# A change to a kernel

A Trainium2 kernel in Tile for eight cores. Each change is traced through the code before it is run; then its result is given, and at the end why.

## The inputs

From the reference program:

~~~python
kernel_name = 'mk_adj_resnorm_d2_adj_r2_b72ab8'
_drawn_inputs = setup_float32
def setup_float32(seed: int=0):
    np.random.seed(seed)
    _w = jnp.asarray
    def _rec_inputs():
        import jax
        import jax.numpy as jnp
        _gk = jax.random.key(0)
        x = -0.0002928 + 1 * jax.random.normal(jax.random.fold_in(_gk, 1), (128, 128, 256), jnp.float32)
        _a = jax.random.bernoulli(jax.random.fold_in(_gk, 2), 0.0625, (128, 128, 128))
        _a = jnp.logical_or(_a, jnp.swapaxes(_a, -1, -2))
        _a = jnp.logical_or(_a, jnp.eye(128, dtype=bool))
        _af = _a.astype(jnp.float32)
        _af = _af * jax.random.uniform(jax.random.fold_in(_gk, 3), (128, 128, 128), jnp.float32, 0.05, 1)
        adj = _af
        return (x, adj)
    x, adj = _rec_inputs()
    def _L0_gnn_setup():
        import jax, jax.numpy as jnp
        import numpy as np
        B, N, DIN, DOUT, K = (4, 1024, 256, 256, 3)
        key = jax.random.key(0)
        ks = jax.random.split(key, 8)
        X = jax.random.normal(ks[0], (B, N, DIN), dtype=jnp.float32)
        A = jax.random.uniform(ks[1], (B, N, N), dtype=jnp.float32)
        Wv = jax.random.normal(ks[2], (DIN, DOUT), dtype=jnp.float32) * 0.02
        bv = jax.random.normal(ks[3], (DOUT,), dtype=jnp.float32) * 0.02
        aw = jax.random.normal(ks[4], (2 * DOUT, 1), dtype=jnp.float32) * 0.05
        ab = jax.random.normal(ks[5], (1,), dtype=jnp.float32) * 0.05
        Wk = jax.random.normal(ks[6], (K, DIN, DOUT), dtype=jnp.float32) * 0.02
        bk = jax.random.normal(ks[7], (K, DOUT), dtype=jnp.float32) * 0.02
        return {'X': X, 'A': A, 'Wv': Wv, 'bv': bv, 'aw': aw, 'ab': ab, 'Wk': Wk, 'bk': bk}
    _L0_gnn_all = _L0_gnn_setup()
    _L0_gnn_in = {k: v for k, v in _L0_gnn_all.items() if k in ('Wv', 'bv', 'aw', 'ab', 'Wk', 'bk')}
    del _L0_gnn_all
    def _L1_gnn_setup():
        import jax, jax.numpy as jnp
        import numpy as np
        EPS = 1e-06
        key = jax.random.key(0)
        k1, k2, k3 = jax.random.split(key, 3)
        B, N, F, O = (8, 2048, 256, 256)
        x = jax.random.normal(k1, (B, N, F), dtype=jnp.float32)
        adj = jax.random.uniform(k2, (B, N, N), dtype=jnp.float32)
        W = jax.random.normal(k3, (O, 2 * F), dtype=jnp.float32) * (1.0 / np.sqrt(2 * F))
        return {'x': x, 'adj': adj, 'W': W}
    _L1_gnn_all = _L1_gnn_setup()
    _L1_gnn_in = {k: v for k, v in _L1_gnn_all.items() if k in ('W',)}
    del _L1_gnn_all
    return {'x': x, 'adj': adj, 'L0_gnn_Wv': _L0_gnn_in['Wv'], 'L0_gnn_bv': _L0_gnn_in['bv'], 'L0_gnn_aw': _L0_gnn_in['aw'], 'L0_gnn_ab': _L0_gnn_in['ab'], 'L0_gnn_Wk': _L0_gnn_in['Wk'], 'L0_gnn_bk': _L0_gnn_in['bk'], 'L1_gnn_W': _L1_gnn_in['W']}
def setup_float32(seed=0):
    import zlib
    import numpy as np
    out = dict(_drawn_inputs(seed))
    spreads = {}
    factors = {'L0_gnn_Wv': 4.412, 'L0_gnn_bv': 23.531, 'L0_gnn_aw': 4.499}
    for name, (base, spread) in spreads.items():
        noise = np.random.default_rng([zlib.crc32(name.encode()), seed]).standard_normal(out[name].shape)
        drawn = base * np.exp(spread * noise) if base else spread * noise
        out[name] = jnp.asarray(drawn.astype(out[name].dtype))
    for name, factor in factors.items():
        out[name] = (out[name] * factor).astype(out[name].dtype)
    return out
def setup_inputs():
    return {k: jnp.asarray(v).astype(jnp.bfloat16) for k, v in setup_float32(0).items()}
~~~

## The kernel

This version passes the check below.

~~~python
import concourse.bass as bass
from concourse import mybir
from concourse.libnrt import (
    PhysicalAddress,
    get_dma_mask_from_physical,
    logical_to_physical_core_id,
)
AF = mybir.ActivationFunctionType
OP = mybir.AluOpType
BF = mybir.dt.bfloat16
FP = mybir.dt.float32
ENG = mybir.EngineType
NB = 16
NP = NB // 2
NG = NB // 4
D = 256
N = 128
EPS_HI = 0x8D / 2.0**47
ORDER = """
w.0 w.1 w.2 w.3 w.4 w.5 w.6 w.7 w.8 w.9 w.10 w.11 w.12 xp.0 vt w.13 xc.0 vc w.14 v xp.1 vb tz.0.2 dg.0 te.0.2
qa.0 dd.0 p2.0 da.1 da.0 bb ha.0 bc tm.0.2 tz.4.4 xc.1 p2c.0 tz.8.4 te.4.4 ta.0.2 p2.2 te.8.4 tm.4.4 p2.4 ta.4.4
ts.0.2 p2.3 tl.0.2 p2c.2 xb.2 tm.8.4 ts.4.4 ti.0.2 qa.2 p2c.3 tl.4.4 tn.0.2 p2c.4 ti.4.4 xb.0 qb.0 tn.4.4 qa.3
qc.0 dg.1 ta.8.4 xb.3 qb.3 dd.1 hb.0 qc.3 qb.2 r.0 ts.8.4 xb.4 ha.3 qc.2 tl.8.4 ra.0 hb.3 ti.8.4 xb.5 rs.0
tz.12.4 r.3 rr.0 ha.2 tn.8.4 te.12.4 ra.3 p2.5 yd.0 y0.0 hb.2 y1.0 da.2 a0.0 p2c.5 rs.3 qa.4 ac0.0 r.2 qb.4 rr.3
a1.0 tm.12.4 ha.4 qc.4 ra.2 ta.12.4 o0.0 ac1.0 yd.3 rs.2 hb.4 o1.0 y1.3 rr.2 y0.3 a1.3 r.4 z.0 ts.12.4 a0.3 yd.2
tz.2.2 ra.4 za.0 ac0.3 y1.2 qa.5 ac1.3 zs.0 o0.3 te.2.2 y0.2 o1.3 ze.0 rs.4 zr.0 a1.2 tl.12.4 n1.0 qb.5 rr.4
n0.0 p2.7 z.3 qc.5 a0.2 yd.4 zs.3 ha.5 ac0.2 sd.0 hb.5 y0.4 p2c.7 da.3 ti.12.4 ze.3 r.5 o0.2 ac1.2 a0.4 y1.4
zr.3 ra.5 o1.2 tn.12.4 ac0.4 qa.7 n1.3 z.2 n0.3 qb.7 tm.2.2 sd.3 a1.4 rs.5 qc.7 ha.7 ta.2.2 za.2 rr.5 hb.7 zs.2
ac1.4 o0.4 r.7 yd.5 ze.2 o1.4 y0.5 zr.2 y1.5 a0.5 ra.7 n1.2 a1.5 n0.2 ac0.5 ts.2.2 p2.6 rs.7 ac1.5 o0.5 z.4 rr.7
sd.2 o1.5 p2c.6 tl.2.2 zs.4 ti.2.2 qa.6 z.5 yd.7 ze.4 y0.7 qb.6 zr.4 yb.7 za.5 ha.6 qc.6 n1.4 n0.4 zs.5 a0.7
hb.6 tn.2.2 ac0.7 p2.1 ze.5 sd.4 r.6 zr.5 qa.1 p2c.1 n1.5 rs.6 o0.7 y1.7 qb.1 n0.5 rr.6 ha.1 z0.7 qc.1 sd.5 yd.6
zs0.7 a1.7 y0.6 hb.1 y1.6 ac1.7 zg0.7 r.1 a1.6 a0.6 ac1.6 o1.7 ze0.7 rs.1 zr0.7 ac0.6 z1.7 rr.1 o0.6 nb0.7 zs1.7
n0.7 yd.1 o1.6 zg1.7 yb.1 y0.1 sd0.7 y1.1 ze1.7 z0.6 a0.1 zr1.7 a1.1 zs0.6 ac0.1 n1.7 zg0.6 ac1.1 z1.6 sd1.7
o0.1 ze0.6 zs1.6 zr0.6 o1.1 zg1.6 n0.6 ze1.6 z.1 sd0.6 zr1.6 nb1.6 zs.1 n1.6 sd1.6 ze.1 zr.1 n0.1 n1.1 sd.1
""".split()
ALPHA_ON_DVE = {0, 4, 8}
SPLIT = {6, 7}
RES_ON_POOL = {0, 2, 4, 5}
Z_BY_ACT = {0, 2, 5}
R_BY_ACT = {7}
BIAS_BY_MAX = {0, 2, 3, 4, 5}
XB_ON_DVE = set()
RA_ON_DVE = {0, 2, 7}
ZA_ON_DVE = {0, 2, 5}
P2_ON_DVE = {0}
Q_ON_DVE = set()
AD_ON_DVE = {1}
RR_BY_ACT = set()
ZR_BY_ACT = {14}
XT_ON_DVE = {1}
N_ON_ACT = {13, 14}
Y_ON_ACT = {1, 7}
BC_ON_ACT = True
YA_ON_DVE = set()
def input_shard_spec():
    b = ("core_a", "core_b", "hbm")
    return {"x": (b, None, None), "adj": (b, None, None)}
def kernel(tc, ins, outs):
    nc = tc.nc
    x, adj, out = ins["x"], ins["adj"], outs[0]
    Wv, bv, aw, ab = ins["L0_gnn_Wv"], ins["L0_gnn_bv"], ins["L0_gnn_aw"], ins["L0_gnn_ab"]
    Wk, bk, W1 = ins["L0_gnn_Wk"], ins["L0_gnn_bk"], ins["L1_gnn_W"]
    with (
        tc.sbuf_pool(name="const", bufs=1) as cp,
        tc.sbuf_pool(name="work", bufs=6) as wp,
        tc.psum_pool(name="pt", bufs=2) as pt,
        tc.psum_pool(name="pm", bufs=6) as pm,
    ):
        chunks = [c for p in range(NP) for c in ([(p, 0, 1), (p, 1, 1)] if p in SPLIT else [(p, 0, 2)])]
        stage = {c: cp.tile([N, 8, c[2], D], BF, name=f"stage{c[0]}{c[1]}") for c in chunks}
        res = {c: cp.tile([N, c[2], D], BF, name=f"res{c[0]}{c[1]}") for c in chunks}
        xT = cp.tile([N, 2, NB * N], BF, name="xT")
        xn = cp.tile([N, NB, D], BF, name="xn")
        ajT = cp.tile([N, NB, N], BF, name="ajT")
        adT = cp.tile([N, NB + 1, N], BF, name="adT")
        wk = cp.tile([N, 3, 2, D], BF, name="wk")
        wvT = cp.tile([N, 2, D], BF, name="wvT")
        w1T = cp.tile([N, 4, D], BF, name="w1T")
        bks = cp.tile([N, D], BF, name="bks")
        rows = cp.tile([6, N], BF, name="rows")
        abb = cp.tile([N, 1], BF, name="abb")
        ones = cp.tile([N, N], BF, name="ones")
        tT = cp.tile([N, NB, N], BF, name="tT")
        eps5 = cp.tile([N, 1], FP, name="eps5")
        eps12 = cp.tile([1, 2, N], BF, name="eps12")
        mhalf = cp.tile([N, 2], FP, name="mhalf")
        xflat = x.rearrange("b n d -> (b n) d")
        aflat = adj.rearrange("b i j -> (b i) j")
        xr = x.rearrange("b n d -> n b d")
        nc.vector.memset(ones[:], 1.0)
        nc.vector.memset(bks[:], 0.0)
        nc.vector.memset(eps5[:], 1e-5)
        nc.vector.memset(eps12[:, 0, :], EPS_HI)
        nc.vector.memset(eps12[:, 1, :], 1e-12 - EPS_HI)
        nc.vector.memset(mhalf[:], -0.5)
        def ld_xT(q, b0, nb):
            rs = slice(b0 * N, (b0 + nb) * N)
            q.dma_start_transpose(out=xT[:, :, rs], in_=xflat[rs, :])
        def ld_aT(b0, nb):
            nc.sync.dma_start_transpose(out=ajT[:, b0:b0 + nb, :], in_=aflat[b0 * N:(b0 + nb) * N, :])
        nc.scalar.dma_start(out=xn[:, 0:2, :], in_=xr[:, 0:2, :])
        nc.sync.dma_start_transpose(out=wvT[:], in_=Wv[:, :])
        nc.gpsimd.dma_start(out=rows[0:4, :], in_=aw.rearrange("(k o) u -> k (o u)", k=4))
        nc.gpsimd.dma_start(out=rows[4:6, :], in_=bv.rearrange("(k o) -> k o", k=2))
        nc.scalar.dma_start(out=xn[:, 2:4, :], in_=xr[:, 2:4, :])
        wkr = Wk.rearrange("k (c p) o -> p k c o", p=N)
        nc.scalar.preload_act_table_set("natural_log_exp_and_others")
        nc.scalar.dma_start(out=wk[:, 1:3, :, :], in_=wkr[:, 1:3, :, :])
        nc.scalar.dma_start(out=wk[:, 0:1, :, :], in_=wkr[:, 0:1, :, :])
        nc.gpsimd.dma_start(out=abb[:], in_=ab[:].partition_broadcast(N))
        nc.gpsimd.dma_start(out=bks[0:3, :], in_=bk[:, :])
        ld_aT(0, 8)
        ld_xT(nc.sync, 4, 4)
        ld_xT(nc.sync, 8, 4)
        ld_xT(nc.sync, 12, 4)
        ld_aT(8, 8)
        nc.sync.dma_start(out=xn[:, 4:8, :], in_=xr[:, 4:8, :])
        nc.sync.dma_start_transpose(out=w1T[:], in_=W1[:, :])
        nc.sync.dma_start(out=xn[:, 8:16, :], in_=xr[:, 8:16, :])
        idt = adT[:, 0, :]
        nc.gpsimd.affine_select(
            out=idt, in_=ones[:], pattern=[[-1, N]], compare_op=OP.is_equal, fill=0.0, base=0, channel_multiplier=1
        )
        cols = cp.tile([N, 6], BF, name="cols")
        vb = cp.tile([N, 4], BF, name="vb")
        bsum = cp.tile([N, D], BF, name="bsum")
        nbsum = cp.tile([N, D], BF, name="nbsum")
        cst = cp.tile([N, 1], FP, name="cst")
        cst2 = cp.tile([N, 1], FP, name="cst2")
        deg = cp.tile([N, NB], FP, name="deg")
        rdeg = cp.tile([N, NB, 1], FP, name="rdeg")
        epsd = cp.tile([N, NB], FP, name="epsd")
        T = {}
        def f_w(k):
            if k == 0:
                T["w"] = pm.tile([N, D], FP, name="wps", tag="pm")
            nc.tensor.matmul(T["w"][:], lhsT=ones[:], rhs=ones[:, 0:1].broadcast_to([N, D]), start=True, stop=True)
        def f_xp(k):
            T["xp", k] = pm.tile([N, 2, 2 * N], BF, name="xps", tag="pm")
            for c in range(2):
                for u in range(2):
                    nc.tensor.transpose(
                        T["xp", k][:, c, u * N:(u + 1) * N], xn[:, 2 * k + u, c * N:(c + 1) * N], idt
                    )
        def f_xc(k):
            dst = xT[:, :, 2 * k * N:(2 * k + 2) * N]
            (nc.vector.tensor_copy if k in XT_ON_DVE else nc.scalar.copy)(dst, T["xp", k][:])
        def f_vt():
            T["rows"] = pt.tile([N, 6], BF, name="rowps", tag="pt")
            nc.tensor.transpose(T["rows"][:], rows[:], idt[0:6, 0:6])
        def f_vc():
            nc.vector.tensor_copy(cols[:], T["rows"][:])
        def f_v():
            T["v"] = pt.tile([N, 5], FP, name="vps", tag="pt")
            for k in range(2):
                for c in range(2):
                    for h in range(2):
                        nc.tensor.matmul(
                            T["v"][:, 2 * k + c:2 * k + c + 1], lhsT=wvT[:, h, c * N:(c + 1) * N],
                            rhs=cols[:, 2 * k + h:2 * k + h + 1], start=(h == 0), stop=(h == 1),
                        )
            for i in range(4):
                nc.tensor.matmul(
                    T["v"][:, 4:5], lhsT=cols[:, 4 + i % 2:5 + i % 2].broadcast_to([N, N]), rhs=cols[:, i:i + 1],
                    start=(i == 0), stop=(i == 3),
                )
        def f_vb():
            nc.vector.tensor_copy(vb[:], T["v"][:, 0:4])
            nc.vector.tensor_tensor(out=cst[:], in0=T["v"][:, 4:5], in1=abb[:], op=OP.add)
            nc.vector.tensor_scalar(out=cst2[:], in0=cst[:], scalar1=0.2, scalar2=None, op0=OP.mult)
        def vrep(k, c):
            return vb[:, 2 * k + c:2 * k + c + 1].broadcast_to([N, N])
        def f_tz(b0, nb):
            z = T["z", b0] = pt.tile([N, nb, N], FP, name="zps", tag="pt")
            for c in range(2):
                nc.tensor.matmul(z[:], lhsT=vrep(1, c), rhs=xT[:, c, b0 * N:(b0 + nb) * N], start=(c == 0), stop=False)
            for b in range(nb):
                for c in range(2):
                    nc.tensor.matmul(z[:, b, :], lhsT=xT[:, c, (b0 + b) * N:(b0 + b + 1) * N], rhs=vrep(0, c),
                                     start=False, stop=(b == nb - 1 and c == 1))
        def f_te(b0, nb):
            T["e2", b0] = wp.tile([N, nb, N], BF, name="e2")
            nc.scalar.activation(T["e2", b0][:], T["z", b0][:], AF.Exp, bias=cst2[:], scale=0.2)
            T["e1", b0] = wp.tile([N, nb, N], BF, name="e1")
            nc.scalar.activation(T["e1", b0][:], T["z", b0][:], AF.Exp, bias=cst[:])
        def f_tm(b0, nb):
            T["e", b0] = wp.tile([N, nb, N], BF, name="e")
            nc.vector.tensor_tensor(out=T["e", b0][:], in0=T["e1", b0][:], in1=T["e2", b0][:], op=OP.max)
        def f_ta(b0, nb):
            T["al", b0] = wp.tile([N, nb, N], BF, name="al")
            eng = nc.vector if b0 in ALPHA_ON_DVE else nc.gpsimd
            eng.tensor_tensor(out=T["al", b0][:], in0=T["e", b0][:], in1=ajT[:, b0:b0 + nb, :], op=OP.mult)
        def f_ts(b0, nb):
            T["rs", b0] = pt.tile([N, nb], FP, name="sps", tag="pt")
            rs = T["rs", b0]
            for k in range(2):
                nc.tensor.matmul(rs[:], lhsT=eps12[:, k, :], rhs=ones[0:1, 0:nb], start=(k == 0), stop=False)
            for b in range(nb):
                nc.tensor.matmul(
                    rs[:, b:b + 1], lhsT=T["al", b0][:, b, :], rhs=ones[:, 0:1], start=False, stop=(b == nb - 1)
                )
        def f_tl(b0, nb):
            T["rc", b0] = wp.tile([N, nb], BF, name="rc")
            with nc.allow_low_precision("the transition matrix is kept in bf16"):
                nc.vector.reciprocal(out=T["rc", b0][:], in_=T["rs", b0][:])
        def f_ti(b0, nb):
            T["ri", b0] = pt.tile([N, nb, N], FP, name="rps", tag="pt")
            for b in range(nb):
                nc.tensor.matmul(
                    T["ri", b0][:, b, :], lhsT=T["rc", b0][:, b:b + 1].broadcast_to([N, N]), rhs=idt,
                    start=True, stop=True,
                )
        def f_tn(b0, nb):
            nc.vector.tensor_tensor(out=tT[:, b0:b0 + nb, :], in0=T["al", b0][:], in1=T["ri", b0][:], op=OP.mult)
        def f_dg(h):
            T["d", h] = pt.tile([N, NB // 2], FP, name="dps", tag="pt")
            for b in range(NB // 2):
                nc.tensor.matmul(
                    T["d", h][:, b:b + 1], lhsT=ajT[:, NB // 2 * h + b, :], rhs=ones[:, 0:1], start=True, stop=True
                )
        def f_dd(h):
            hs = slice(NB // 2 * h, NB // 2 * (h + 1))
            nc.vector.tensor_scalar(out=deg[:, hs], in0=T["d", h][:], scalar1=1e-6, scalar2=None, op0=OP.max)
            nc.vector.reciprocal(out=rdeg[:, hs, 0], in_=deg[:, hs])
            nc.vector.scalar_tensor_tensor(
                out=epsd[:, hs], in0=deg[:, hs], scalar=1e-5, in1=deg[:, hs], op0=OP.mult, op1=OP.mult
            )
        def f_da(g):
            gs = slice(4 * g, 4 * g + 4)
            (nc.vector if g in AD_ON_DVE else nc.gpsimd).tensor_tensor(
                out=adT[:, 4 * g + 1:4 * g + 5, :], in0=ajT[:, gs, :],
                in1=rdeg[:, gs, :].broadcast_to([N, 4, N]), op=OP.mult,
            )
        def f_bb():
            T["bb"] = pt.tile([N, D], FP, name="bps", tag="pt")
            nc.tensor.matmul(T["bb"][:], lhsT=ones[:], rhs=bks[:], start=True, stop=True)
        def f_bc():
            if BC_ON_ACT:
                nc.scalar.copy(bsum[:], T["bb"][:])
                nc.scalar.activation(nbsum[:], T["bb"][:], AF.Copy, scale=-1.0)
                return
            nc.vector.tensor_copy(bsum[:], T["bb"][:])
            nc.vector.tensor_scalar(out=nbsum[:], in0=bsum[:], scalar1=-1.0, scalar2=None, op0=OP.mult)
        def f_xb(p):
            t = T["xb", p] = wp.tile([N, 2, D], BF, name="xb", bufs=8)
            eng = nc.vector if p in XB_ON_DVE else nc.gpsimd
            eng.tensor_tensor(out=t[:], in0=xn[:, 2 * p:2 * p + 2, :], in1=bsum[:, None, :].broadcast_to([N, 2, D]), op=OP.add)
        def xw(ps, p, k, started):
            for u in range(2):
                b = 2 * p + u
                for c in range(2):
                    nc.tensor.matmul(ps[:, u, :], lhsT=xT[:, c, b * N:(b + 1) * N], rhs=wk[:, k, c, :],
                                     start=not started, stop=False)
                    started = True
        def tx(ps, p, src):
            for u in range(2):
                nc.tensor.matmul(ps[:, u, :], lhsT=tT[:, 2 * p + u, :], rhs=src[:, u, :], start=False, stop=(u == 1))
        def f_p2(p):
            ps = T["p2", p] = pm.tile([N, 2, D], FP, name="p2ps", tag="pm")
            for u in range(2):
                b = 2 * p + u
                for c in range(2):
                    nc.tensor.matmul(ps[:, u, :], lhsT=xT[:, c, b * N:(b + 1) * N], rhs=wk[:, 2, c, :],
                                     start=(c == 0), stop=(c == 1))
        def f_p2c(p):
            t = wp.tile([N, 2, D], BF, name="p2", bufs=8)
            (nc.vector.tensor_copy if p in P2_ON_DVE else nc.scalar.copy)(t[:], T["p2", p][:])
            T["p2", p] = t
        def f_qa(p):
            T["q", p] = pm.tile([N, 2, D], FP, name="qps", tag="pm")
            xw(T["q", p], p, 1, False)
        def f_qb(p):
            tx(T["q", p], p, T["p2", p])
        def f_qc(p):
            t = wp.tile([N, 2, D], BF, name="q")
            (nc.vector.tensor_copy if p in Q_ON_DVE else nc.scalar.copy)(t[:], T["q", p][:])
            T["q", p] = t
        def f_ha(p):
            T["h", p] = pm.tile([N, 2, D], FP, name="hps", tag="pm")
            by_max = p in BIAS_BY_MAX
            if not by_max:
                nc.tensor.matmul(
                    T["h", p][:], lhsT=ones[:], rhs=bks[:, None, :].broadcast_to([N, 2, D]), start=True, stop=False
                )
            xw(T["h", p], p, 0, not by_max)
        def f_hb(p):
            tx(T["h", p], p, T["q", p])
        def relu_add(key, src, other, n, pool):
            t = T[key] = wp.tile([N, n, D], BF, name=key[0])
            if pool:
                T["relu", key] = wp.tile([N, n, D], BF, name="relu")
                nc.scalar.activation(T["relu", key][:], src, AF.Relu)
            else:
                nc.vector.scalar_tensor_tensor(out=t[:], in0=src, scalar=0.0, in1=other, op0=OP.max, op1=OP.add)
        def f_r(p):
            if p in BIAS_BY_MAX:
                T["r", p] = wp.tile([N, 2, D], BF, name="r")
                T["relu", ("r", p)] = wp.tile([N, 2, D], BF, name="relu")
                nc.vector.tensor_tensor(
                    out=T["relu", ("r", p)][:], in0=T["h", p][:], in1=nbsum[:, None, :].broadcast_to([N, 2, D]), op=OP.max
                )
            else:
                relu_add(("r", p), T["h", p][:], xn[:, 2 * p:2 * p + 2, :], 2, p in R_BY_ACT)
        def f_ra(p):
            eng = nc.vector if p in RA_ON_DVE else nc.gpsimd
            other = T["xb", p][:] if p in BIAS_BY_MAX else xn[:, 2 * p:2 * p + 2, :]
            eng.tensor_tensor(out=T["r", p][:], in0=T["relu", ("r", p)][:], in1=other, op=OP.add)
        def stats(src, n):
            st = wp.tile([N, 2, 3], FP, name="st")
            nc.vector.bn_stats(
                out=st[:].rearrange("p u s -> p (u s)"), in_=src.rearrange("p u d -> p d u") if n == 2 else src[:, 0, :]
            )
            return st
        def apply(eng, dst, src, m, rstd, u):
            eng.tensor_scalar(
                out=dst[:, u, :], in0=src[:, u, :], scalar1=m[:, u, 1:2], scalar2=rstd[:, u:u + 1],
                op0=OP.subtract, op1=OP.mult,
            )
        def shift(m, rstd, n):
            t = wp.tile([N, n], FP, name="shift")
            nc.vector.scalar_tensor_tensor(
                out=t[:], in0=m[:, 0:n, 1], scalar=-1.0, in1=rstd[:, 0:n], op0=OP.mult, op1=OP.mult
            )
            return t
        def apply_act(dst, src, sh, rstd, u):
            nc.scalar.activation(dst[:, u, :], src[:, u, :], AF.Identity, bias=sh[:, u:u + 1], scale=rstd[:, u:u + 1])
        def f_rs(p):
            m = T["rm", p] = stats(T["r", p][:], 2)
            if p in RR_BY_ACT:
                T["rr", p] = wp.tile([N, 2], FP, name="rr")
                nc.vector.tensor_scalar(
                    out=T["rr", p][:], in0=m[:, :, 2], scalar1=1.0 / D, scalar2=1e-5, op0=OP.mult, op1=OP.add
                )
        def f_rr(p):
            if p in RR_BY_ACT:
                nc.gpsimd.tensor_tensor(out=T["rr", p][:], in0=T["rr", p][:], in1=mhalf[:], op=OP.pow)
                return
            t = T["rr", p] = wp.tile([N, 2], FP, name="rr")
            nc.scalar.activation(t[:], T["rm", p][:, :, 2], AF.Ln, bias=eps5[:], scale=1.0 / D)
            nc.scalar.activation(t[:], t[:], AF.Exp, scale=-0.5)
        def f_yd(p):
            t = T["rr", p]
            nc.vector.tensor_tensor(out=t[:], in0=t[:], in1=deg[:, 2 * p:2 * p + 2], op=OP.mult)
            T["y", p] = wp.tile([N, 2, D], BF, name="y")
        def f_y0(p):
            apply(nc.vector, T["y", p], T["r", p], T["rm", p], T["rr", p], 0)
        def f_yb(p):
            T["yb", p] = shift(T["rm", p], T["rr", p], 2)
        def f_y1(p):
            if p in Y_ON_ACT:
                apply_act(T["y", p], T["r", p], T["yb", p], T["rr", p], 1)
                return
            apply(nc.vector, T["y", p], T["r", p], T["rm", p], T["rr", p], 1)
        def f_a(u, p):
            b = 2 * p + u
            ps = T["a", p, u] = pm.tile([N, 2, 2, N], FP, name="yps", tag="pm")
            for c in range(2):
                nc.tensor.matmul(ps[:, c, :, :], lhsT=T["y", p][:, u, c * N:(c + 1) * N],
                                 rhs=adT[:, 0:b + 2:b + 1, :], start=True, stop=True)
        def f_ac(u, p):
            t = wp.tile([N, 2, 2, N], BF, name="ya", bufs=8)
            (nc.vector.tensor_copy if 2 * p + u in YA_ON_DVE else nc.scalar.copy)(t[:], T["a", p, u][:])
            T["a", p, u] = t
        def f_o(u, p):
            if p in SPLIT:
                ps = T["o", p, u] = pm.tile([N, 1, D], FP, name="ops", tag="pm")
                dst = ps[:, 0, :]
            else:
                if u == 0:
                    T["o", p] = pm.tile([N, 2, D], FP, name="ops", tag="pm")
                dst = T["o", p][:, u, :]
            for i in range(4):
                nc.tensor.matmul(dst, lhsT=T["a", p, u][:, i % 2, i // 2, :], rhs=w1T[:, i, :],
                                 start=(i == 0), stop=(i == 3))
        def f_z(u, p):
            key, n, u0 = ("z", p, u), (2 if u is None else 1), (u or 0)
            src = T["o", p] if u is None else T["o", p, u]
            relu_add(key, src[:], T["y", p][:, u0:u0 + n, :], n, p in Z_BY_ACT)
        def f_za(u, p):
            key = ("z", p, u)
            (nc.vector if p in ZA_ON_DVE else nc.gpsimd).tensor_tensor(out=T[key][:], in0=T["relu", key][:], in1=T["y", p][:], op=OP.add)
        def f_zs(u, p):
            T["zm", p, u] = stats(T["z", p, u][:], 2 if u is None else 1)
        def f_zg(u, p):
            st = T["zm", p, u]
            m = T["zm", p, u] = wp.tile([N, 1, 3], FP, name="mv")
            nc.vector.bn_aggr(out=m[:, 0, 1:3], in_=st[:].rearrange("p u s -> p (u s)"))
        def f_ze(u, p):
            n, b = (2 if u is None else 1), 2 * p + (u or 0)
            T["zr", p, u] = wp.tile([N, n], FP, name="zr")
            nc.vector.scalar_tensor_tensor(
                out=T["zr", p, u][:], in0=T["zm", p, u][:, 0:n, 2], scalar=1.0 / D if n == 2 else 1.0,
                in1=epsd[:, b:b + n], op0=OP.mult, op1=OP.add,
            )
        def f_zr(u, p):
            t = T["zr", p, u]
            if 2 * p + (u or 0) in ZR_BY_ACT:
                nc.gpsimd.tensor_tensor(out=t[:], in0=t[:], in1=mhalf[:, 0:(2 if u is None else 1)], op=OP.pow)
                return
            nc.scalar.activation(t[:], t[:], AF.Ln)
            nc.scalar.activation(t[:], t[:], AF.Exp, scale=-0.5)
        def f_nb(u, p):
            T["nb", p, u] = shift(T["zm", p, u], T["zr", p, u], 2 if u is None else 1)
        def f_n(u, p):
            key, c, i = ((p, u), (p, u, 1), 0) if p in SPLIT else ((p, None), (p, 0, 2), u)
            if 2 * p + u in N_ON_ACT:
                apply_act(res[c], T[("z", *key)], T[("nb", *key)], T[("zr", *key)], i)
                return
            eng = nc.gpsimd if u == 1 and p in RES_ON_POOL else nc.vector
            apply(eng, res[c], T[("z", *key)], T[("zm", *key)], T[("zr", *key)], i)
        ov = out.rearrange("(r b) n d -> n r b d", r=8)
        sent = []
        def f_sd(u, p):
            c = (p, u or 0, 2 if u is None else 1)
            b, n, sem = 2 * p + c[1], c[2], cc.sems[len(sent)]
            for arm in tc.SwitchCoreId([ENG.Pool, ENG.SP], n=256):
                rank = arm.logical % 8
                if rank == 0:
                    if not sent:
                        cc.wait_entry_barrier(synchronizes=[res[c][:]])
                    cc.wait_inc(sem, 3 * 16 + 4 * 8, acquire=[stage[c][:]])
                    nc.sync.dma_start(out=ov[:, 0, b:b + n, :], in_=res[c][:])
                    for i in range(n):
                        nc.sync.dma_start(out=ov[:, 1:8, b + i, :], in_=stage[c][:, 1:8, i, :])
                else:
                    dst = PhysicalAddress.from_phys(
                        logical_to_physical_core_id(arm.logical - rank, arm.node_id_4, trn_type="TRN2")
                    )
                    mask = get_dma_mask_from_physical(arm.pa.phys, dst.phys)
                    cc.remote_dma(
                        stage[c][:, rank, :, :].rearrange("p b d -> p (b d)"),
                        res[c][:].rearrange("p b d -> p (b d)"),
                        remote_sem=sem, pid=dst.pnc, routing_id=dst.rid, dma_engine_mask=mask,
                    )
            sent.append(c)
        pieces = {k[2:]: f for k, f in locals().items() if k.startswith("f_")}
        def emit(piece):
            name, *args = piece.split(".")
            args = [int(a) for a in args]
            base = name.rstrip("01")
            if base in ("a", "ac", "o", "n") or (base in ("z", "zs", "zg", "ze", "zr", "nb", "sd") and base != name):
                args = [int(name[-1])] + args
                name = base
            elif name in ("z", "za", "zs", "ze", "zr", "nb", "sd"):
                args = [None] + args
            pieces[name](*args)
        first_send = next(i for i, piece in enumerate(ORDER) if piece.startswith("sd"))
        opened = max(i for i, piece in enumerate(ORDER[:first_send]) if piece.startswith("da.")) + 1
        with tc.manual_schedule(engines={ENG.PE, ENG.Activation, ENG.DVE, ENG.Pool}):
            for piece in ORDER[:opened]:
                emit(piece)
            with tc.collective(
                replica_groups=[list(range(8))], shared_outs=[stage[c][:] for c in chunks], sems=len(chunks)
            ) as cc:
                for piece in ORDER[opened:]:
                    emit(piece)
~~~

## The check

Each version is built for the chip and then run in the instruction-level simulator with its race detector on. The run must end, and the outputs must be finite and agree with the reference within bounds. A version can fail by a data race, a semaphore race, a deadlock, NaN or inf, wrong values, a read of memory that it has not written, or a refusal by the build. The simulator fills memory that was never written with NaN and refuses most reads of bytes that still belong to an earlier tile. Tile gives a tile its slot at its first write; tiles of one tag take their slots in the order in which the code first writes them, while other ready work may be reordered; a deadlock over slots is found when the kernel is built.

## Change 1, to the kernel above

~~~diff
--- before.py
+++ after.py
@@ -410,6 +410,7 @@
             apply(eng, res[c], T[("z", *key)], T[("zm", *key)], T[("zr", *key)], i)
         ov = out.rearrange("(r b) n d -> n r b d", r=8)
         sent = []
+        counts = {}
         def f_sd(u, p):
             c = (p, u or 0, 2 if u is None else 1)
             b, n, sem = 2 * p + c[1], c[2], cc.sems[len(sent)]
@@ -427,11 +428,17 @@
                         logical_to_physical_core_id(arm.logical - rank, arm.node_id_4, trn_type="TRN2")
                     )
                     mask = get_dma_mask_from_physical(arm.pa.phys, dst.phys)
+                    counts[rank] = counts.get(rank, 0) + bin(mask).count("1")
                     cc.remote_dma(
                         stage[c][:, rank, :, :].rearrange("p b d -> p (b d)"),
                         res[c][:].rearrange("p b d -> p (b d)"),
                         remote_sem=sem, pid=dst.pnc, routing_id=dst.rid, dma_engine_mask=mask,
+                        local_sem=cc.sems[-1],
                     )
+                    if len(sent) == len(chunks) - 1:
+                        cc.wait_inc(
+                            cc.sems[-1], counts[rank], acquire_for_writing=[res[k][:] for k in chunks], block_collective=True
+                        )
             sent.append(c)
         pieces = {k[2:]: f for k, f in locals().items() if k.startswith("f_")}
         def emit(piece):
@@ -450,7 +457,7 @@
             for piece in ORDER[:opened]:
                 emit(piece)
             with tc.collective(
-                replica_groups=[list(range(8))], shared_outs=[stage[c][:] for c in chunks], sems=len(chunks)
+                replica_groups=[list(range(8))], shared_outs=[stage[c][:] for c in chunks], sems=len(chunks) + 1
             ) as cc:
                 for piece in ORDER[opened:]:
                     emit(piece)
~~~

### Trace

1. Hunks in order.
 - Hunk 1 adds a Python dict `counts` beside `sent`, created once per kernel trace.
 - Hunk 2 touches the sender branch of `f_sd` (`rank != 0`). It adds the mask's bit count into `counts[rank]`, gives the remote DMA `local_sem=cc.sems[-1]`, and on the last chunk adds a wait on that semaphore, acquiring every `res` tile for writing.
 - Hunk 3 raises the collective's semaphores from `len(chunks)` to `len(chunks) + 1`. No tile, tag or PSUM bank changes.

2. Semaphore indices. `SPLIT = {6, 7}` and `NP = 8` give 6 whole pairs plus 4 halves, so `len(chunks)` is 10. `sem = cc.sems[len(sent)]` takes index 0 on the first send, 5 on a middle one and 9 on the last. With 11 semaphores, `cc.sems[-1]` is index 10. Does the local semaphore alias a receive semaphore? No: indices 0 to 9 and 10 are disjoint, by the `+ 1` of hunk 3.

3. The last-chunk test. ORDER holds `sd.0 sd.3 sd.2 sd.4 sd.5 sd0.7 sd1.7 sd0.6 sd1.6 sd.1`, ten pieces. `sent.append(c)` stands after the arm loop, so all arms of `sd.1` see `len(sent) == 9`, which equals `len(chunks) - 1`. The wait is placed once per sender arm, in the last chunk, after that arm's DMA. Issuing it after the DMA leaves no cycle between the wait and its own last send.

4. What one core increments. A core executes one arm of each switch, hence ten remote DMAs, each with `local_sem=cc.sems[-1]`. The receiver line `cc.wait_inc(sem, 3 * 16 + 4 * 8, ...)` is 80 for seven senders, which fits masks of 16 engines for three ranks and 8 for four. The Trainium skill's DMA engine page says the participating engines each post +1 and only the full count means the data landed. How `local_sem` counts is not printed. If it counts mask bits m, a core ends at 10m: 160 or 80. If it counted 16 per DMA regardless, the end would be 160.

5. What the wait asks for. Is `counts[rank]` a per-core sum? The addition sits inside `for arm in tc.SwitchCoreId([ENG.Pool, ENG.SP], n=256):`, a Python loop whose body is traced for each arm. The key is `rank = arm.logical % 8`, and `arm.logical - rank` is used as the group's base, so logical ids above 7 are expected among the arms. With 256 arms, each rank 1 to 7 is visited by 32 arms (logical 1, 9, 17, ... 249 for rank 1), all adding to the same key. The dict is never reset per arm.

6. Running the loop for rank 1 with mask size m. First chunk: arm 1 brings `counts[1]` to m, arm 9 to 2m, arm 249 to 32m. Second chunk: arm 1 starts from 32m and makes 33m. After five chunks the total is 160m. Before the last chunk it is 9 * 32m = 288m. In the last chunk arm 1 adds one and emits its wait at 289m; arm 9 emits 290m; arm 249 emits 320m. Only 10m can ever arrive. For m = 8 the wait is 2312 against 80; for m = 16 it is 4624 against 160. Even the 160 of the alternative in step 4 falls short. Only a loop yielding eight arms, one per rank, would make the value 10m; the printed `n=256` and the modulo speak against that.

7. Remaining places. The data path: `res[c]` is still read by the same DMA and `stage[c]` is still written under the same `sem`. Rank 0 gains no wait and its 80 per receive semaphore is unaltered. `acquire_for_writing=[res[k][:] for k in chunks]` names ten tiles, all written by the `f_n` pieces before `sd.1`. Nothing writes `res` afterwards, so no new conflict arises. The handling of `acquire_for_writing` and `block_collective` is left out of the printed lines.

8. Weighing. Indices, placement and data accesses close. The wait value does not: it sums the mask bits over all arms sharing a rank, while one core performs only its own arm's ten DMAs. Ranks 1 to 7 would then wait at the end for increments that never come, on every schedule, without any earlier wrong value. The forecast is a hang at the final local-semaphore wait, whether the builder finds the shortage or the simulator stops. The remaining doubt is whether the unseen switch yields just eight arms.

Verdict before the run: it deadlocks (chance of passing: 17 in 100).

### Result

The version deadlocked.

~~~text
concourse.bass_interp.DeadlockException: Deadlock detected!
 Core 2 deadlocked waiting for Sem97 (barrier_Pool_Activation_PE_DVE_SP_release), sem=0 is_ge 1 in instruction I-18956
 Core 2 deadlocked waiting for Sem110 (collective_9_88), sem=0 is_ge 80 in instruction I-25543
~~~

## Trying a fix

Steps 5 and 6 found it. The message does not name `cc.sems[-1]`; core 2's `Sem110 (collective_9_88)`, 0 against 80, and barrier `Sem97` are likely held up behind that oversized Pool wait. The count must be one arm's mask bits over ten chunks, without shared state.

~~~diff
--- before.py
+++ after.py
@@ -411,5 +411,4 @@
         ov = out.rearrange("(r b) n d -> n r b d", r=8)
         sent = []
-        counts = {}
         def f_sd(u, p):
             c = (p, u or 0, 2 if u is None else 1)
@@ -429,5 +428,4 @@
                     )
                     mask = get_dma_mask_from_physical(arm.pa.phys, dst.phys)
-                    counts[rank] = counts.get(rank, 0) + bin(mask).count("1")
                     cc.remote_dma(
                         stage[c][:, rank, :, :].rearrange("p b d -> p (b d)"),
@@ -438,5 +436,6 @@
                     if len(sent) == len(chunks) - 1:
                         cc.wait_inc(
-                            cc.sems[-1], counts[rank], acquire_for_writing=[res[k][:] for k in chunks], block_collective=True
+                            cc.sems[-1], len(chunks) * bin(mask).count("1"),
+                            acquire_for_writing=[res[k][:] for k in chunks], block_collective=True,
                         )
             sent.append(c)
~~~

Source and destination cores do not change between chunks, so one arm's mask gives the same bit count each time; ten times it is 80 or 160, whatever the number of arms. The wait then fits what that core can receive. The risks are that `local_sem` counts differently from the mask bits, or that the blocking wait clashes with the padding of receive counts at the join. The likelier outcome is a pass. Chance of passing: 66 in 100.

The patched version passed the check.

The pass confirms that a total taken from one arm's own mask, for ten sends, can be met; the patched version was not run on a chip. It cures the fault and gives up no part of the change: local semaphore, `acquire_for_writing` and blocking wait all stay. The try asks for a count "without shared state", which is stricter than needed: a dict with a separate key for each arm would give the same total. That `Sem110` and `Sem97` stood behind the Pool wait is a guess at left-out lines.

## Why change 1 failed

Python that runs while the kernel is traced adds up over all arms, while a core executes one arm per switch. A total announced in an arm may count only the increments that the core running that arm will receive. With `block_collective=True` the announcement is an executed Pool wait, so a total that is too large stops the core there; without it the wait for every announced count at the kernel's end could not be met either. Before the change no send had a `local_sem=` argument, and the receive total was a constant. A chip would hang as well: the Trainium skill's page on hangs lists unsatisfiable semaphore waits first (not run).

The trace in hindsight. Steps 5 and 6 decided it, and their arithmetic recounts correctly, 2312 and 4624 included, for logical ids that run evenly over the 256 arms; the ids themselves are not printed. One statement is false. Step 7 says "Rank 0 gains no wait", but the join pads the other arms up to the largest total and every announced count is awaited at the kernel's end. Step 4 left open how `local_sem` counts; the passing total of mask bits times ten agrees with its first reading and speaks against the second. With a mask of 8 the second would bring 160 increments to a wait for 80, and the 80 not counted would be ordered neither after the wait nor after the counted ones, which is a race; none was reported. Step 8 left open whether the switch yields only eight arms; the deadlock, and its cure by a per-arm total, speak against eight. The message names a receive semaphore at 80, not the local wait the trace pointed to.

To carry over. When a semaphore total is accumulated in Python inside a loop over switch arms, count how many arms share each key, and compare the sum with what one core's single arm increments.
